# A change to a kernel

A Trainium2 kernel in raw Bass for eight cores. Each change is traced through the code before it is run; then its result is given, and at the end why.

## The inputs

From the reference program:

~~~python
kernel_name = 'mk_sandwich_d1_jaxref_4096_a152df'
def setup_inputs(seed: int = 0):
    np.random.seed(seed)
    _w = jnp.asarray
    def _L0_attn_setup():
        import jax, jax.numpy as jnp
        import numpy as np
        BH = 32
        BW = 32
        key = jax.random.key(seed)
        k1, k2, k3, k4 = jax.random.split(key, 4)
        B, S, K, N = (2, 2048, 4096, 4096)
        data = jax.random.normal(k1, (B, S, K), dtype=jnp.float32)
        weight = jax.random.normal(k2, (N, K), dtype=jnp.float32) * 0.02
        bias = jax.random.normal(k3, (N,), dtype=jnp.float32) * 0.02
        Nb, Kb = (N // BH, K // BW)
        block_on = jax.random.uniform(k4, (Nb, Kb)) < 0.3
        mask = jnp.repeat(jnp.repeat(block_on, BH, axis=0), BW, axis=1).astype(jnp.int32)
        return {'data': data, 'mask': mask, 'weight': weight, 'bias': bias}
    _L0_attn_in = _L0_attn_setup()
    def _L0_ffn_setup():
        import jax, jax.numpy as jnp
        import numpy as np
        NUM_EXPERTS = 4
        HIDDEN = 4096
        RANK = 8
        ALPHA = 8.0
        SCALE = ALPHA / RANK
        key = jax.random.key(seed)
        ks = jax.random.split(key, 6)
        B, T, H, E, R = (4, 4096, HIDDEN, NUM_EXPERTS, RANK)
        x = jax.random.normal(ks[0], (B, T, H), dtype=jnp.float32)
        W_up = jax.random.normal(ks[1], (H, H), dtype=jnp.float32) / np.sqrt(H)
        gate_w = jax.random.normal(ks[2], (E, H), dtype=jnp.float32) / np.sqrt(H)
        expert_bias = jnp.zeros((E,), dtype=jnp.float32)
        lora_A = jax.random.normal(ks[3], (E, R, H), dtype=jnp.float32) / np.sqrt(H)
        lora_B = jax.random.normal(ks[4], (E, H, R), dtype=jnp.float32) * 0.01
        return {'x': x, 'W_up': W_up, 'gate_w': gate_w, 'expert_bias': expert_bias, 'lora_A': lora_A, 'lora_B': lora_B}
    _L0_ffn_in = _L0_ffn_setup()
    _d = {
        "L0_attn_data": _L0_attn_in["data"],
        "L0_attn_mask": _L0_attn_in["mask"],
        "L0_attn_weight": _L0_attn_in["weight"],
        "L0_attn_bias": _L0_attn_in["bias"],
        "L0_ffn_W_up": _L0_ffn_in["W_up"],
        "L0_ffn_gate_w": _L0_ffn_in["gate_w"],
        "L0_ffn_expert_bias": _L0_ffn_in["expert_bias"],
        "L0_ffn_lora_A": _L0_ffn_in["lora_A"],
        "L0_ffn_lora_B": _L0_ffn_in["lora_B"],
    }
    _x0 = _d["L0_attn_data"]
    _d["L0_attn_data"] = jax.random.normal(jax.random.fold_in(jax.random.key(seed), 1), (1, 8192, 4096), dtype=_x0.dtype)
    del _x0
    return _d
~~~

## The kernel

This version passes the check below.

~~~python
import numpy as np
import ml_dtypes
from contextlib import ExitStack
import concourse.bass as bass
import concourse.mybir as mybir
from concourse.bass_utils import run_bass_kernel_spmd
F32 = mybir.dt.float32
BF16 = mybir.dt.bfloat16
I32 = mybir.dt.int32
AF = mybir.ActivationFunctionType
ALU = mybir.AluOpType
AX = mybir.AxisListType
D = 4096
T = 1024
TC = 8
KC = 32
JN = 16
NS = 256
HALF = 2048
NCORES = 8
CK = 8
CW = CK * NS
NCH = JN * KC // CK
RING = 12
FIRST = [(0, 0), (1, 0), (0, 1), (1, 1), (2, 0), (2, 1)] + [(j, i) for i in range(2, 5) for j in range(3)] + \
    [(0, 5), (1, 5), (0, 6), (2, 5), (1, 6), (0, 7), (2, 6), (1, 7), (2, 7)]
LAST = [(13, 0), (14, 0), (13, 1), (14, 1), (15, 0), (15, 1)] + [(j, i) for i in range(2, 8) for j in (13, 14, 15)]
ATTN = [(j, i) for j in range(JN) for i in range(TC)]
FFN = FIRST + [(j, i) for j in range(3, 13) for i in range(TC)] + LAST
NB = len(ATTN)
POS = {(3, j, i): s for s, (j, i) in enumerate(ATTN)}
POS.update({(5, j, i): NB + s for s, (j, i) in enumerate(FFN)})
TILE_END = [max(POS[3 if t < JN else 5, t % JN, i] for i in range(TC)) + 1 for t in range(2 * JN)]
TILE_HEAD = [min(POS[3 if t < JN else 5, t % JN, i] for i in range(TC)) for t in range(2 * JN)]
ROW_END = [max(POS[5, j, i] for j in range(JN)) for i in range(TC)]
TR_A = [5, 7, 10, 13, 16, 19, 21, 24]
TR_B = [6, 8, 11, 14, 17, 20, 22, 25]
SQ_A = [0, 0, 0, 9, 12, 15, 18, 21]
SQ_B = [0, 0, 0, 10, 13, 16, 19, 22]
GATE = [7, 9, 12, 15, 18, 21, 23, 26]
def build_program():
    nc = bass.Bass("TRN2", target_bir_lowering=False, dynamic_dma_scratch_size=4096)
    i_x = nc.dram_tensor("x", [T, D], F32, kind="ExternalInput").ap()
    i_mw = nc.dram_tensor("mw", [NCH, 128, CW], I32, kind="ExternalInput").ap()
    i_bw = nc.dram_tensor("bw", [NCH, 128, CW], F32, kind="ExternalInput").ap()
    i_bu = nc.dram_tensor("bu", [NCH, 128, CW], F32, kind="ExternalInput").ap()
    i_ag = nc.dram_tensor("agh", [128, 32 * 36], F32, kind="ExternalInput").ap()
    i_bb = nc.dram_tensor("bb", [32, D], F32, kind="ExternalInput").ap()
    i_bias = nc.dram_tensor("bias", [1, D], F32, kind="ExternalInput").ap()
    i_eb = nc.dram_tensor("ebias", [1, 4], F32, kind="ExternalInput").ap()
    i_id = nc.dram_tensor("ident", [128, 128], BF16, kind="ExternalInput").ap()
    i_g = nc.dram_tensor("gmat", [128, 128], BF16, kind="ExternalInput").ap()
    i_tw = nc.dram_tensor("tiew", [1, 4], F32, kind="ExternalInput").ap()
    d_xmid = nc.dram_tensor("xmid", [T, D], F32, kind="Internal").ap()
    o_y = nc.dram_tensor("y", [T, D], F32, kind="ExternalOutput").ap()
    with ExitStack() as st:
        sb = lambda n, s, d: st.enter_context(nc.sbuf_tensor(n, s, d))
        psum = lambda n, s, d: st.enter_context(nc.psum_tensor(n, s, d))
        sem = lambda n: st.enter_context(nc.semaphore(n))
        fm = sb("fm", [128, KC * 1024], BF16)
        mo = sb("mo", [128, TC * 4096], BF16)
        wr = sb("wr", [128, RING * CW], BF16)
        stage = sb("stage", [128, 4 * CW], F32)
        agb = sb("agb", [128, 32 * 36], BF16)
        zfm = sb("zfm", [128, T], BF16)
        biasb = sb("biasb", [128, 2 * NS], BF16)
        bbj = sb("bbj", [128, 3 * NS], BF16)
        identb = sb("identb", [128, 128], BF16)
        gmatb = sb("gmatb", [128, 128], BF16)
        psj = sb("psj", [128, 4 * 64], BF16)
        bm = sb("bm", [128, 4 * 64], BF16)
        acc = sb("acc", [128, 2 * 128], F32)
        junk = sb("junk", [128, NS], BF16)
        bnst = sb("bnst", [128, 8 * 6], F32)
        bnmv = sb("bnmv", [128, 2 * 4], F32)
        rq1 = sb("rq1", [128, 2 * 4], F32)
        st2 = sb("st2", [128, 6 * 8], F32)
        st3 = sb("st3", [128, 8 * 6], F32)
        st4 = sb("st4", [128, 8 * 7], F32)
        hs3 = sb("hs3", [128, 8 * 4], F32)
        lg = sb("lg", [128, 4], F32)
        lgm = sb("lgm", [128, 2], F32)
        ohm = sb("ohm", [128, 8], F32)
        zpb = sb("zpb", [128, 32], BF16)
        ebias_b = sb("ebias_b", [128, 4], F32)
        tiew_b = sb("tiew_b", [128, 4], F32)
        epsv = sb("epsv", [128, 1], F32)
        pm = [psum("pm%d" % b, [128, 512], F32) for b in range(4)]
        pt = [psum("pt%d" % b, [128, 1024], BF16) for b in range(2)]
        pk = [psum("pk%d" % b, [128, 512], F32) for b in range(2)]
        d_const = [sem("d_const%d" % n) for n in range(2)]
        d_eb = [sem("d_eb%d" % n) for n in range(2)]
        d_ag = sem("d_ag")
        d_bias = [sem("d_bias%d" % n) for n in range(2)]
        d_bb = [sem("d_bb%d" % n) for n in range(3)]
        d_x = [sem("d_x%d" % n) for n in range(8)]
        d_mask = [sem("d_mask%d" % n) for n in range(4)]
        d_w = [sem("d_w%d" % n) for n in range(RING)]
        d_xr = [sem("d_xr%d" % n) for n in range(4)]
        d_xm = [sem("d_xm%d" % n) for n in range(4)]
        d_xf = [sem("d_xf%d" % n) for n in range(4)]
        d_y = [sem("d_y%d" % n) for n in range(4)]
        v_k = sem("v_k")
        v_bn = sem("v_bn")
        v_r1 = sem("v_r1")
        v_seg = sem("v_seg")
        v_bm = sem("v_bm")
        v_wm = sem("v_wm")
        v_ev = sem("v_ev")
        v_s2 = sem("v_s2")
        v_s3 = sem("v_s3")
        v_s4 = sem("v_s4")
        v_res = sem("v_res")
        v_n3 = sem("v_n3")
        v_gate = sem("v_gate")
        v_zt = sem("v_zt")
        v_y = sem("v_y")
        a_sd1 = sem("a_sd1")
        a_n1 = sem("a_n1")
        a_tev = sem("a_tev")
        a_q = sem("a_q")
        a_sd2 = sem("a_sd2")
        a_sd3 = sem("a_sd3")
        a_sd4 = sem("a_sd4")
        a_sq3 = sem("a_sq3")
        a_ev = sem("a_ev")
        a_xc = sem("a_xc")
        t_tr = sem("t_tr")
        t_g = sem("t_g")
        t_mm = sem("t_mm")
        t_z = sem("t_z")
        t_zt = sem("t_zt")
        mof = mo[:, :].bitcast(F32)
        stagei = stage[:, :].bitcast(I32)
        fm_v = fm[:, :].rearrange("p (kc t) -> p kc t", t=1024)
        xin = lambda c: mof[:, (c % 4) * 4096:(c % 4 + 1) * 4096]
        xh1 = lambda c: wr[:, (8 + 2 * (c % 2)) * CW:(10 + 2 * (c % 2)) * CW]
        slot = lambda q: wr[:, (q % RING) * CW:(q % RING + 1) * CW]
        mslot = lambda q: stagei[:, (q % 4) * CW:(q % 4 + 1) * CW]
        xhalf = lambda i, h: stage[:, (i % 2) * 4096 + h * HALF:(i % 2) * 4096 + (h + 1) * HALF]
        mohalf = lambda i, h: mo[:, i * 4096 + h * HALF:i * 4096 + (h + 1) * HALF]
        moblk = lambda j, i: mo[:, i * 4096 + j * NS:i * 4096 + (j + 1) * NS]
        accs = lambda j, i: acc[:, i * 16 + j:i * 16 + j + 1]
        accq = lambda j, i: acc[:, 128 + i * 16 + j:128 + i * 16 + j + 1]
        acc_v = acc[:, :].rearrange("p (s i j) -> p s i j", s=2, j=16)
        SUM, SQ, VAR, SD, R, C = range(6)
        s2 = lambda f, i, n: st2[:, f * 8 + i:f * 8 + i + n]
        s3 = lambda f, i: st3[:, i * 6 + f:i * 6 + f + 1]
        s4 = lambda f, i: st4[:, i * 7 + f:i * 7 + f + 1]
        LN2_SET = [(0, 1), (1, 1), (2, 1), (3, 5)]
        w_cnt = lambda q: 16 * (q // RING + 1)
        def sync_prog(e):
            e.dma_start(out=identb[:, :], in_=i_id[:, :]).then_inc(d_const[0], 16)
            def load_x(c):
                for h in range(2):
                    if c >= 4:
                        e.wait_ge(a_n1, c - 3)
                    e.dma_start(out=xin(c)[:, h * HALF:(h + 1) * HALF],
                                in_=i_x[c * 128:(c + 1) * 128, h * HALF:(h + 1) * HALF]
                                ).then_inc(d_x[(c % 4) * 2 + h], 16)
            def load_mask(q):
                if q >= 4:
                    e.wait_ge(v_seg, q - 3)
                e.dma_start(out=mslot(q), in_=i_mw[q, :, :]).then_inc(d_mask[q % 4], 16)
            for c in range(4):
                load_x(c)
            e.dma_start(out=gmatb[:, :], in_=i_g[:, :]).then_inc(d_const[1], 16)
            for c in range(4, 8):
                load_mask(c - 4)
                load_x(c)
            for q in range(4, NCH):
                load_mask(q)
            for i in range(TC):
                for h in range(2):
                    s = (i % 2) * 2 + h
                    if i < 2:
                        e.wait_ge(v_seg, NCH - 3 + s)
                    else:
                        e.wait_ge(v_n3, 2 * (i - 2) + h + 1)
                        e.wait_ge(a_sq3, 2 * (i - 2) + h + 1)
                        e.wait_ge(d_xm[s], 16 * (i // 2))
                    e.dma_start(out=xhalf(i, h),
                                in_=i_x[i * 128:(i + 1) * 128, h * HALF:(h + 1) * HALF]).then_inc(d_xr[s], 16)
            def load_xmid(i):
                for h in range(2):
                    s = (i % 2) * 2 + h
                    e.wait_ge(d_xm[s], 16 * (i // 2 + 1))
                    if i < 2:
                        e.wait_ge(v_n3, 2 * (i + 6) + h + 1)
                        e.wait_ge(a_sq3, 2 * (i + 6) + h + 1)
                        e.wait_ge(d_xm[s], 16 * 4)
                    else:
                        e.wait_ge(d_y[s], 16 * (i // 2))
                    e.dma_start(out=xhalf(i, h),
                                in_=d_xmid[i * 128:(i + 1) * 128, h * HALF:(h + 1) * HALF]).then_inc(d_xf[s], 16)
            load_xmid(0)
            load_xmid(1)
            for i in range(TC):
                for h in range(2):
                    e.wait_ge(v_y, 2 * i + h + 1)
                    e.dma_start(out=o_y[i * 128:(i + 1) * 128, h * HALF:(h + 1) * HALF],
                                in_=xhalf(i, h)).then_inc(d_y[(i % 2) * 2 + h], 16)
                if i + 2 < TC:
                    load_xmid(i + 2)
            for s in range(4):
                e.wait_ge(d_y[s], 16 * 4)
                e.wait_ge(d_xm[s], 16 * 4)
        def gpsimd_prog(e):
            def load_w(t, c):
                q = 4 * t + c
                src = i_bw if t < JN else i_bu
                if t >= 3:
                    e.wait_ge(t_mm, TILE_END[t - 3])
                e.dma_start(out=slot(q), in_=src[q % NCH, :, :]).then_inc(d_w[q % RING], 16)
            def load_bias(j):
                if j >= 2:
                    e.wait_ge(v_ev, TILE_END[j - 2])
                e.dma_start(out=biasb[:, (j % 2) * NS:(j % 2 + 1) * NS],
                            in_=i_bias[0:1, j * NS:(j + 1) * NS].broadcast_to([128, NS])
                            ).then_inc(d_bias[j % 2], 16)
            def load_bb(j):
                if j >= 3:
                    e.wait_ge(t_mm, TILE_END[JN + j - 3])
                e.dma_start(out=bbj[0:32, (j % 3) * NS:(j % 3 + 1) * NS],
                            in_=i_bb[:, j * NS:(j + 1) * NS]).then_inc(d_bb[j % 3], 16)
            load_bias(0)
            load_bias(1)
            for c in range(4):
                e.wait_ge(d_x[((c + 3) % 4) * 2 + 1], 16 * ((c + 3) // 4 + 1))
                load_w(0, c)
            e.dma_start(out=agb[:, :], in_=i_ag[:, :]).then_inc(d_ag, 16)
            e.wait_ge(d_x[7], 32)
            for c in range(4):
                load_w(1, c)
            for c in range(4):
                e.wait_ge(t_tr, 4 * 7 if c < 2 else 4 * 8)
                load_w(2, c)
            e.wait_ge(v_k, 4)
            for j in range(3):
                load_bb(j)
            for t in range(3, 2 * JN):
                for c in range(4):
                    load_w(t, c)
                if 2 <= t - 1 < JN:
                    load_bias(t - 1)
                if t - JN >= 3:
                    load_bb(t - JN)
        def tensor_prog(e):
            def transposes(n, src, groups):
                for g in groups:
                    seq = 4 * n + g
                    if seq >= 2:
                        e.wait_ge(a_tev, seq - 1)
                    for u in range(8):
                        kc = g * 8 + u
                        ins = e.transpose(pt[g % 2][:, u * 128:(u + 1) * 128],
                                          src[:, kc * 128:(kc + 1) * 128], identb[:, :])
                    ins.then_inc(t_tr, 1)
            def mask_groups(q):
                e.wait_ge(v_seg, q + 1)
                if q >= 2:
                    e.wait_ge(v_bm, q - 1)
                e.matmul(pk[q % 2][:, 0:64], gmatb[:, :], psj[:, (q % 4) * 64:(q % 4 + 1) * 64],
                         start=True, stop=True).then_inc(t_g, 1)
            def acc_chunk(bank, t, i, c, stop):
                for u in range(CK):
                    k = c * CK + u
                    ins = e.matmul(bank[:, 0:NS], fm[:, k * 1024 + i * 128:k * 1024 + (i + 1) * 128],
                                   slot(4 * t + c)[:, u * NS:(u + 1) * NS],
                                   start=(k == 0), stop=(stop and k == KC - 1))
                return ins
            def bank_free(s):
                if s >= 4:
                    if s - 4 < NB:
                        e.wait_ge(v_ev, s - 3)
                    else:
                        e.wait_ge(a_ev, 2 * (s - 4 - NB) + 2)
            def attn_block(j, i):
                s = POS[3, j, i]
                bank_free(s)
                for c in range(4):
                    if s == TILE_HEAD[j]:
                        e.wait_ge(v_wm, 4 * j + c + 1)
                    ins = acc_chunk(pm[s % 4], j, i, c, True)
                ins.then_inc(t_mm, 1)
            def gates(i):
                e.wait_ge(a_tev, 32 + 4 * i + 4)
                if i >= 2:
                    e.wait_ge(v_zt, i - 1)
                for k in range(KC):
                    ins = e.matmul(pk[i % 2][:, 0:36], fm[:, k * 1024 + i * 128:k * 1024 + (i + 1) * 128],
                                   agb[:, k * 36:(k + 1) * 36], start=(k == 0), stop=(k == KC - 1))
                ins.then_inc(t_z, 1)
            def z_transpose(i):
                e.wait_ge(v_gate, 6 * i + 6)
                e.transpose(pk[i % 2][:, :].bitcast(BF16)[0:32, 512:640], zpb[:, :], identb[:, :]).then_inc(t_zt, 1)
            def ffn_block(j, i):
                s = POS[5, j, i]
                t = JN + j
                bank_free(s)
                for c in range(4):
                    if s == TILE_HEAD[t]:
                        e.wait_ge(d_w[(4 * t + c) % RING], w_cnt(4 * t + c))
                    acc_chunk(pm[s % 4], t, i, c, False)
                    if j == 0 and c == 1:
                        z_transpose(i)
                if j == 0:
                    e.wait_ge(v_zt, i + 1)
                if s == TILE_HEAD[t]:
                    e.wait_ge(d_bb[j % 3], 16 * (j // 3 + 1))
                e.matmul(pm[s % 4][:, 0:NS], zfm[:, i * 128:(i + 1) * 128],
                         bbj[:, (j % 3) * NS:(j % 3 + 1) * NS], start=False, stop=True).then_inc(t_mm, 1)
            e.wait_ge(d_const[0], 16)
            for c in range(5):
                e.wait_ge(a_n1, c + 1)
                transposes(c, xh1(c), range(4))
            e.wait_ge(d_const[1], 16)
            mask_groups(0)
            e.wait_ge(a_n1, 6)
            transposes(5, xh1(5), range(4))
            mask_groups(1)
            e.wait_ge(a_n1, 7)
            transposes(6, xh1(6), range(4))
            e.wait_ge(a_tev, 16)
            for c in range(4):
                if c == 1:
                    mask_groups(2)
                    e.wait_ge(a_n1, 8)
                    transposes(7, xh1(7), range(4))
                if c == 2:
                    mask_groups(3)
                e.wait_ge(v_wm, c + 1)
                for i in range(4):
                    ins = acc_chunk(pm[i], 0, i, c, True)
                    if c == 3:
                        ins.then_inc(t_mm, 1)
            mask_groups(4)
            e.wait_ge(a_tev, 32)
            for j in range(JN):
                for i in range(TC):
                    if j == 0 and i < 4:
                        continue
                    attn_block(j, i)
                    if j == 0 and i < 7:
                        mask_groups(i + 1)
                    elif i % 2 == 0 and j + 1 < JN:
                        mask_groups(4 * (j + 1) + i // 2)
                    if j == JN - 1:
                        for r in range(TC):
                            mid_tensor(e, r, i, transposes, gates)
            for n, (j, i) in enumerate(FFN):
                ffn_block(j, i)
                for r in range(TC):
                    mid_tensor(e, r, 8 + n, transposes, gates)
        def mid_tensor(e, r, p, transposes, gates):
            if p == TR_A[r]:
                e.wait_ge(v_n3, 2 * r + 1)
                transposes(TC + r, mo[:, r * 4096:(r + 1) * 4096], (0, 1))
            if p == TR_B[r]:
                e.wait_ge(v_n3, 2 * r + 2)
                transposes(TC + r, mo[:, r * 4096:(r + 1) * 4096], (2, 3))
            if p == GATE[r]:
                if r == 0:
                    e.wait_ge(d_ag, 16)
                    e.wait_ge(v_bm, NCH)
                gates(r)
        def vector_prog(e):
            def ln1(c):
                for h in range(2):
                    e.wait_ge(d_x[(c % 4) * 2 + h], 16 * (c // 4 + 1))
                    for u in range(4):
                        n = 4 * h + u
                        e.bn_stats(bnst[:, 6 * n:6 * n + 6], xin(c)[:, n * 512:(n + 1) * 512]).then_inc(v_bn, 1)
                b = c % 4
                e.wait_ge(v_bn, 9 * c + 8)
                e.bn_aggr(bnmv[:, 2 * b:2 * b + 2], bnst[:, :]).then_inc(v_bn, 1)
                e.wait_ge(a_sd1, c + 1)
                e.reciprocal(rq1[:, 2 * b:2 * b + 1], bnmv[:, 2 * b + 1:2 * b + 2]).then_inc(v_r1, 1)
                e.wait_ge(v_r1, 2 * c + 1)
                e.scalar_tensor_tensor(rq1[:, 2 * b + 1:2 * b + 2], in0=bnmv[:, 2 * b:2 * b + 1], scalar=-1.0,
                                       in1=rq1[:, 2 * b:2 * b + 1], op0=ALU.mult, op1=ALU.mult).then_inc(v_r1, 1)
            def mask_sum(q):
                e.wait_ge(d_mask[q % 4], 16 * (q // 4 + 1))
                if q >= 4:
                    e.wait_ge(t_g, q - 3)
                with nc.allow_low_precision(reason="a block sum of mask ints is compared with zero"):
                    e.tensor_reduce(out=psj[:, (q % 4) * 64:(q % 4 + 1) * 64],
                                    in_=mslot(q).rearrange("p (g w) -> p g w", w=32),
                                    axis=AX.X, op=ALU.add).then_inc(v_seg, 1)
            def mask_apply(q):
                b = bm[:, (q % 4) * 64:(q % 4 + 1) * 64]
                e.wait_ge(t_g, q + 1)
                if q >= 4:
                    e.wait_ge(v_wm, q - 3)
                e.tensor_single_scalar(out=b, in_=pk[q % 2][:, 0:64], scalar=0.0, op=ALU.is_gt).then_inc(v_bm, 1)
                e.wait_ge(d_w[q % RING], w_cnt(q))
                e.wait_ge(v_bm, q + 1)
                ap = slot(q).rearrange("p (g w) -> p g w", w=32)
                e.tensor_tensor(out=ap, in0=ap, in1=b.unsqueeze(2).broadcast_to([128, 64, 32]),
                                op=ALU.mult).then_inc(v_wm, 1)
            def evict(j, i):
                s = POS[3, j, i]
                if i == 0:
                    e.wait_ge(d_bias[j % 2], 16 * (j // 2 + 1))
                e.wait_ge(t_mm, s + 1)
                e.scalar_tensor_tensor(out=moblk(j, i), in0=pm[s % 4][:, 0:NS], scalar=1.0,
                                       in1=biasb[:, (j % 2) * NS:(j % 2 + 1) * NS],
                                       op0=ALU.mult, op1=ALU.add, accum_out=accs(j, i)).then_inc(v_ev, 1)
            def ln2(g):
                i, n = LN2_SET[g]
                e.wait_ge(v_ev, POS[3, JN - 1, i + n - 1] + 1)
                e.wait_ge(a_q, POS[3, JN - 1, i + n - 1] + 1)
                e.reduce_sum(st2[:, 0:16].rearrange("p (f i) -> p f i", i=8)[:, :, i:i + n],
                             acc_v[:, :, i:i + n, :], axis=AX.X).then_inc(v_s2, 1)
                e.wait_ge(v_s2, 4 * g + 1)
                e.tensor_mul(s2(VAR, i, n), s2(SUM, i, n), s2(SUM, i, n)).then_inc(v_s2, 1)
                e.wait_ge(v_s2, 4 * g + 2)
                e.scalar_tensor_tensor(s2(VAR, i, n), in0=s2(SQ, i, n), scalar=float(D), in1=s2(VAR, i, n),
                                       op0=ALU.mult, op1=ALU.subtract).then_inc(v_s2, 1)
            def ln2_r(g):
                i, n = LN2_SET[g]
                e.wait_ge(a_sd2, g + 1)
                e.reciprocal(s2(R, i, n), s2(SD, i, n)).then_inc(v_s2, 1)
            def residual(i, h):
                n = (i % 2) * 2 + h
                e.wait_ge(d_xr[n], 16 * (i // 2 + 1))
                e.wait_ge(v_s2, 4 * min(i, 3) + 4)
                e.scalar_tensor_tensor(out=xhalf(i, h), in0=mohalf(i, h), scalar=s2(R, i, 1),
                                       in1=xhalf(i, h), op0=ALU.mult, op1=ALU.add,
                                       accum_out=hs3[:, 4 * i + h:4 * i + h + 1]).then_inc(v_res, 1)
            def ln3(i):
                e.wait_ge(v_res, 2 * i + 2)
                e.wait_ge(a_sq3, 2 * i + 2)
                e.reduce_sum(st3[:, i * 6:i * 6 + 2], hs3[:, 4 * i:4 * i + 4].rearrange("p (f h) -> p f h", h=2),
                             axis=AX.X).then_inc(v_s3, 1)
                e.wait_ge(v_s3, 5 * i + 1)
                e.tensor_mul(s3(VAR, i), s3(SUM, i), s3(SUM, i)).then_inc(v_s3, 1)
                e.wait_ge(v_s3, 5 * i + 2)
                e.scalar_tensor_tensor(s3(VAR, i), in0=s3(SQ, i), scalar=float(D), in1=s3(VAR, i),
                                       op0=ALU.mult, op1=ALU.subtract).then_inc(v_s3, 1)
                e.tensor_scalar(s3(C, i), s3(SUM, i), 1.0 / D, None, ALU.mult).then_inc(v_s3, 1)
            def ln3_r(i):
                e.wait_ge(a_sd3, i + 1)
                e.reciprocal(s3(R, i), s3(SD, i)).then_inc(v_s3, 1)
            def apply3(i):
                e.wait_ge(v_s3, 5 * i + 5)
                for h in range(2):
                    e.tensor_scalar(out=mohalf(i, h), in0=xhalf(i, h), scalar1=s3(C, i),
                                    scalar2=s3(R, i), op0=ALU.subtract,
                                    op1=ALU.mult).then_inc(v_n3, 1)
            def gate(i):
                b = 6 * i
                z = pk[i % 2]
                e.wait_ge(t_z, i + 1)
                e.tensor_add(lg[:, :], z[:, 32:36], ebias_b[:, :]).then_inc(v_gate, 1)
                e.wait_ge(v_gate, b + 1)
                e.reduce_max(lgm[:, 0:1], lg[:, :], axis=AX.X).then_inc(v_gate, 1)
                e.wait_ge(v_gate, b + 2)
                e.scalar_tensor_tensor(ohm[:, 0:4], in0=lg[:, :], scalar=lgm[:, 0:1], in1=tiew_b[:, :],
                                       op0=ALU.is_ge, op1=ALU.mult).then_inc(v_gate, 1)
                e.wait_ge(v_gate, b + 3)
                e.reduce_max(lgm[:, 1:2], ohm[:, 0:4], axis=AX.X).then_inc(v_gate, 1)
                e.wait_ge(v_gate, b + 4)
                e.tensor_scalar(ohm[:, 4:8], ohm[:, 0:4], lgm[:, 1:2], None, ALU.is_equal).then_inc(v_gate, 1)
                e.wait_ge(v_gate, b + 5)
                if i >= 1:
                    e.wait_ge(t_zt, i)
                e.tensor_tensor(out=zpb[:, :].rearrange("p (x r) -> p x r", r=8),
                                in0=z[:, 0:32].rearrange("p (x r) -> p x r", r=8),
                                in1=ohm[:, 4:8].unsqueeze(2).broadcast_to([128, 4, 8]),
                                op=ALU.mult).then_inc(v_gate, 1)
            def z_copy(i):
                e.wait_ge(t_zt, i + 1)
                e.tensor_copy(out=zfm[0:32, i * 128:(i + 1) * 128],
                              in_=pk[i % 2][:, :].bitcast(BF16)[0:32, 512:640]).then_inc(v_zt, 1)
            def c2_all():
                e.wait_ge(v_s2, 16)
                e.scalar_tensor_tensor(s2(C, 0, 8), in0=s2(SUM, 0, 8), scalar=-1.0 / D, in1=s2(R, 0, 8),
                                       op0=ALU.mult, op1=ALU.mult).then_inc(v_s2, 1)
            def ln4(i):
                b = 6 * i
                e.wait_ge(a_ev, 2 * (ROW_END[i] - NB) + 2)
                e.reduce_sum(st4[:, i * 7:i * 7 + 2], acc_v[:, :, i, :], axis=AX.X).then_inc(v_s4, 1)
                e.wait_ge(v_s4, b + 1)
                e.tensor_mul(s4(VAR, i), s4(SUM, i), s4(SUM, i)).then_inc(v_s4, 1)
                e.wait_ge(v_s4, b + 2)
                e.scalar_tensor_tensor(s4(VAR, i), in0=s4(SQ, i), scalar=float(D), in1=s4(VAR, i),
                                       op0=ALU.mult, op1=ALU.subtract).then_inc(v_s4, 1)
                e.wait_ge(a_sd4, i + 1)
                e.reciprocal(s4(R, i), s4(SD, i)).then_inc(v_s4, 1)
                e.wait_ge(v_s4, b + 4)
                e.scalar_tensor_tensor(s4(C, i), in0=s4(SUM, i), scalar=-1.0 / D, in1=s4(R, i),
                                       op0=ALU.mult, op1=ALU.mult).then_inc(v_s4, 1)
                e.wait_ge(v_s4, b + 5)
                e.wait_ge(v_s2, 17)
                e.tensor_add(s4(C + 1, i), s4(C, i), s2(C, i, 1)).then_inc(v_s4, 1)
            def final(i):
                for h in range(2):
                    e.wait_ge(a_xc, 2 * i + h + 1)
                    e.scalar_tensor_tensor(out=xhalf(i, h), in0=mohalf(i, h), scalar=s4(R, i),
                                           in1=xhalf(i, h), op0=ALU.mult, op1=ALU.add).then_inc(v_y, 1)
            e.memset(epsv[:, :], 1e-5).then_inc(v_k, 1)
            e.memset(zfm[:, :], 0.0).then_inc(v_k, 1)
            e.memset(bbj[:, :], 0.0).then_inc(v_k, 1)
            e.memset(psj[:, :], 0.0).then_inc(v_k, 1)
            e.wait_ge(v_k, 4)
            for c in range(TC):
                ln1(c)
                if c >= 4:
                    mask_sum(c - 4)
                if c >= 5:
                    mask_apply(c - 5)
            mask_apply(3)
            mask_sum(4)
            e.wait_ge(a_n1, TC)
            for j in range(JN - 1):
                for i in range(TC):
                    evict(j, i)
                    q = 4 * (j + 1) + (i + 1) // 2
                    if i % 2 == 0:
                        mask_apply(q)
                    elif q < NCH:
                        mask_sum(q)
            J = JN - 1
            e.wait_ge(d_eb[0], 16)
            e.wait_ge(d_eb[1], 16)
            evict(J, 0)
            ln2(0)
            ln2_r(0)
            residual(0, 0)
            evict(J, 1)
            residual(0, 1)
            evict(J, 2)
            ln2(1)
            ln2_r(1)
            ln3(0)
            ln3_r(0)
            apply3(0)
            residual(1, 0)
            ln2(2)
            evict(J, 3)
            residual(1, 1)
            ln2_r(2)
            evict(J, 4)
            ln3(1)
            ln3_r(1)
            evict(J, 5)
            apply3(1)
            evict(J, 6)
            evict(J, 7)
            gate(0)
            ln2(3)
            residual(2, 0)
            ln2_r(3)
            z_copy(0)
            residual(2, 1)
            ln3(2)
            gate(1)
            ln3_r(2)
            z_copy(1)
            apply3(2)
            residual(3, 0)
            residual(3, 1)
            ln3(3)
            ln3_r(3)
            apply3(3)
            for i in range(4, TC + 2):
                if i < TC:
                    residual(i, 0)
                    residual(i, 1)
                gate(i - 2)
                z_copy(i - 2)
                if i < TC:
                    ln3(i)
                    ln3_r(i)
                    apply3(i)
            c2_all()
            for i in range(TC):
                ln4(i)
                final(i)
        def scalar_prog(e):
            def sqrt(sm, cnt, dst, src, done):
                e.wait_ge(sm, cnt)
                e.activation(dst, src, AF.Sqrt, bias=epsv[:, 0:1], scale=1.0 / (D * D)).then_inc(done, 1)
            def tev(n, i, groups):
                for g in groups:
                    e.wait_ge(t_tr, 4 * n + g + 1)
                    e.copy(out=fm_v[:, g * 8:(g + 1) * 8, i * 128:(i + 1) * 128],
                           in_=pt[g % 2][:, :].rearrange("p (a b) -> p a b", b=128)).then_inc(a_tev, 1)
            def square(j, i):
                s = POS[3, j, i]
                e.wait_ge(v_ev, s + 1)
                if s >= 1:
                    e.wait_ge(a_q, s)
                e.activation(junk[:, :], moblk(j, i), AF.Square, accum_out=accq(j, i)).then_inc(a_q, 1)
            def sqrt2(g):
                i, n = LN2_SET[g]
                sqrt(v_s2, 4 * g + 3, s2(SD, i, n), s2(VAR, i, n), a_sd2)
            def sqrt3(i):
                sqrt(v_s3, 5 * i + 3, s3(SD, i), s3(VAR, i), a_sd3)
            def sq3(i, h):
                n = (i % 2) * 2 + h
                e.wait_ge(v_res, 2 * i + h + 1)
                e.dma_start(out=d_xmid[i * 128:(i + 1) * 128, h * HALF:(h + 1) * HALF],
                            in_=xhalf(i, h)).then_inc(d_xm[n], 16)
                e.activation(mohalf(i, h), xhalf(i, h), AF.Square,
                             accum_out=hs3[:, 4 * i + 2 + h:4 * i + 3 + h]).then_inc(a_sq3, 1)
            def ffn_evict(n):
                j, i = FFN[n]
                s = NB + n
                e.wait_ge(t_mm, s + 1)
                e.activation(out=moblk(j, i), in_=pm[s % 4][:, 0:NS], func=AF.Identity,
                             accum_out=accs(j, i)).then_inc(a_ev, 1)
                if n == 0:
                    e.wait_ge(a_q, NB)
                else:
                    e.wait_ge(a_ev, 2 * n)
                e.activation(out=junk[:, :], in_=pm[s % 4][:, 0:NS], func=AF.Square,
                             accum_out=accq(j, i)).then_inc(a_ev, 1)
            def close(i):
                sqrt(v_s4, 6 * i + 3, s4(SD, i), s4(VAR, i), a_sd4)
                e.wait_ge(v_s4, 6 * i + 6)
                for h in range(2):
                    e.wait_ge(d_xf[(i % 2) * 2 + h], 16 * (i // 2 + 1))
                    e.activation(xhalf(i, h), xhalf(i, h), AF.Identity, bias=s4(C + 1, i), scale=1.0).then_inc(a_xc, 1)
            e.dma_start(out=ebias_b[:, :], in_=i_eb.broadcast_to([128, 4])).then_inc(d_eb[0], 16)
            e.dma_start(out=tiew_b[:, :], in_=i_tw.broadcast_to([128, 4])).then_inc(d_eb[1], 16)
            e.wait_ge(v_k, 1)
            for c in range(TC):
                b = c % 4
                e.wait_ge(v_bn, 9 * c + 9)
                e.activation(bnmv[:, 2 * b + 1:2 * b + 2], bnmv[:, 2 * b + 1:2 * b + 2], AF.Sqrt,
                             bias=epsv[:, 0:1], scale=1.0).then_inc(a_sd1, 1)
                e.wait_ge(v_r1, 2 * c + 2)
                if c >= 2:
                    e.wait_ge(t_tr, 4 * (c - 1))
                e.activation(xh1(c), xin(c), AF.Identity, bias=rq1[:, 2 * b + 1:2 * b + 2],
                             scale=rq1[:, 2 * b:2 * b + 1]).then_inc(a_n1, 1)
                if c >= 1:
                    tev(c - 1, c - 1, range(4))
            tev(TC - 1, TC - 1, range(4))
            for j in range(JN - 1):
                for i in range(TC):
                    square(j, i)
            J = JN - 1
            square(J, 0)
            sqrt2(0)
            sq3(0, 0)
            square(J, 1)
            sq3(0, 1)
            square(J, 2)
            sqrt2(1)
            sqrt3(0)
            sq3(1, 0)
            sqrt2(2)
            square(J, 3)
            tev(TC, 0, (0, 1))
            sq3(1, 1)
            square(J, 4)
            sqrt3(1)
            tev(TC, 0, (2, 3))
            square(J, 5)
            square(J, 6)
            square(J, 7)
            sqrt2(3)
            tev(TC + 1, 1, (0, 1))
            sq3(2, 0)
            for n in range(len(FFN)):
                p = 8 + n
                ffn_evict(n)
                for i in range(1, TC):
                    if i >= 2 and p == TR_A[i]:
                        tev(TC + i, i, (0, 1))
                    if p == TR_B[i]:
                        tev(TC + i, i, (2, 3))
                if p == 8:
                    sq3(2, 1)
                    sqrt3(2)
                for i in range(3, TC):
                    if p == SQ_A[i]:
                        sq3(i, 0)
                    if p == SQ_B[i]:
                        sq3(i, 1)
                        sqrt3(i)
                for i in range(TC):
                    if NB + n == ROW_END[i]:
                        close(i)
        with nc.Block() as blk:
            blk.sync(sync_prog)
            blk.tensor(tensor_prog)
            blk.vector(vector_prog)
            blk.scalar(scalar_prog)
            blk.gpsimd(gpsimd_prog)
    return nc
def _host_layout(inputs):
    x = np.asarray(inputs["L0_attn_data"], np.float32).reshape(8192, D)
    mask = np.ascontiguousarray(np.asarray(inputs["L0_attn_mask"], np.int32).T)
    WT = np.ascontiguousarray(np.asarray(inputs["L0_attn_weight"], np.float32).T)
    WU = np.ascontiguousarray(np.asarray(inputs["L0_ffn_W_up"], np.float32).T)
    def chunks(a):
        return np.ascontiguousarray(
            a.reshape(KC // CK, CK, 128, JN, NS).transpose(3, 0, 2, 1, 4).reshape(NCH, 128, CW))
    mw = chunks(mask)
    bw = chunks(WT)
    bu = chunks(WU)
    lA = np.asarray(inputs["L0_ffn_lora_A"], np.float32).reshape(32, D)
    gw = np.asarray(inputs["L0_ffn_gate_w"], np.float32)
    AG = np.concatenate([lA, gw], axis=0)
    agh = np.ascontiguousarray(
        AG.T.reshape(KC, 128, 36).transpose(1, 0, 2).reshape(128, KC * 36))
    bb = np.ascontiguousarray(
        np.asarray(inputs["L0_ffn_lora_B"], np.float32).transpose(0, 2, 1).reshape(32, D))
    bias = np.asarray(inputs["L0_attn_bias"], np.float32).reshape(1, D)
    ebias = np.asarray(inputs["L0_ffn_expert_bias"], np.float32).reshape(1, 4)
    ident = np.eye(128, dtype=ml_dtypes.bfloat16)
    gmat = np.zeros((128, 128), dtype=ml_dtypes.bfloat16)
    for g in range(4):
        gmat[g * 32:(g + 1) * 32, g * 32:(g + 1) * 32] = 1
    tiew = np.array([[4.0, 3.0, 2.0, 1.0]], dtype=np.float32)
    shared = dict(mw=mw, bw=bw, bu=bu, agh=agh, bb=bb, bias=bias, ebias=ebias,
                  ident=ident, gmat=gmat, tiew=tiew)
    in_maps = []
    for c in range(NCORES):
        m = dict(shared)
        m["x"] = np.ascontiguousarray(x[c * T:(c + 1) * T])
        in_maps.append(m)
    return in_maps
def kernel(**inputs):
    in_maps = _host_layout(inputs)
    nc = build_program()
    res = run_bass_kernel_spmd(nc, in_maps, core_ids=list(range(NCORES)))
    out = np.concatenate([np.asarray(r["y"], np.float32) for r in res.results], axis=0)
    return np.ascontiguousarray(out.reshape(1, 8192, D))
~~~

## The check

Each version is built for the chip and then run in the instruction-level simulator with its race detector on. The run must end, and the outputs must be finite and agree with the reference within bounds. A version can fail by a data race, a semaphore race, a deadlock, NaN or inf, wrong values, a read of memory that it has not written, or a refusal by the build. The simulator fills memory that was never written with NaN and refuses most reads of bytes that still belong to an earlier tile. The race detector takes semaphore waits and drains, with what follows from them, as order. Queue order serves between TensorE's matmuls and transposes, except in the row-tile case below; on another engine it does not order a compute instruction's write after an earlier compute instruction's read, whatever the distance. It also counts as data races, when nothing orders them, two engines on one PSUM bank and 32-partition quadrant, reads included; two matmuls from different row tiles of one tiling mode into one bank and quadrant; and two Pool instructions in which different Q7 cores both read or both write the same 16 partitions, the cores being counted from each operand's start partition. A wait on an engine's compute instruction covers its earlier compute instructions. Most reads of SBUF or PSUM bytes last written under another tensor's name are refused, padding included.

## Change 1, to the kernel above

~~~diff
--- before.py
+++ after.py
@@ -24,9 +24,12 @@
 RING = 12
 FIRST = [(0, 0), (1, 0), (0, 1), (1, 1), (2, 0), (2, 1)] + [(j, i) for i in range(2, 5) for j in range(3)] + \
     [(0, 5), (1, 5), (0, 6), (2, 5), (1, 6), (0, 7), (2, 6), (1, 7), (2, 7)]
-LAST = [(13, 0), (14, 0), (13, 1), (14, 1), (15, 0), (15, 1)] + [(j, i) for i in range(2, 8) for j in (13, 14, 15)]
+LAST = [(12, 0), (13, 0), (15, 0), (12, 1), (13, 1), (15, 1), (12, 2), (14, 0), (13, 2), (14, 1), (15, 2), (14, 2)] + \
+    [(j, i) for i in range(3, 8) for j in (12, 13, 14, 15)]
+XBUF = [0, 1, 2, 0, 3, 1, 4, 0, 5, 1, 2, 3, 4, 0, 5, 1]
+XUSE = [XBUF[:n].count(XBUF[n]) for n in range(16)]
 ATTN = [(j, i) for j in range(JN) for i in range(TC)]
-FFN = FIRST + [(j, i) for j in range(3, 13) for i in range(TC)] + LAST
+FFN = FIRST + [(j, i) for j in range(3, 12) for i in range(TC)] + LAST
 NB = len(ATTN)
 POS = {(3, j, i): s for s, (j, i) in enumerate(ATTN)}
 POS.update({(5, j, i): NB + s for s, (j, i) in enumerate(FFN)})
@@ -64,7 +67,7 @@
         agb = sb("agb", [128, 32 * 36], BF16)
         zfm = sb("zfm", [128, T], BF16)
         biasb = sb("biasb", [128, 2 * NS], BF16)
-        bbj = sb("bbj", [128, 3 * NS], BF16)
+        bbj = sb("bbj", [128, 4 * NS], BF16)
         identb = sb("identb", [128, 128], BF16)
         gmatb = sb("gmatb", [128, 128], BF16)
         psj = sb("psj", [128, 4 * 64], BF16)
@@ -92,14 +95,15 @@
         d_eb = [sem("d_eb%d" % n) for n in range(2)]
         d_ag = sem("d_ag")
         d_bias = [sem("d_bias%d" % n) for n in range(2)]
-        d_bb = [sem("d_bb%d" % n) for n in range(3)]
+        d_bb = [sem("d_bb%d" % n) for n in range(4)]
         d_x = [sem("d_x%d" % n) for n in range(8)]
         d_mask = [sem("d_mask%d" % n) for n in range(4)]
         d_w = [sem("d_w%d" % n) for n in range(RING)]
+        d_wl = sem("d_wl")
         d_xr = [sem("d_xr%d" % n) for n in range(4)]
         d_xm = [sem("d_xm%d" % n) for n in range(4)]
-        d_xf = [sem("d_xf%d" % n) for n in range(4)]
-        d_y = [sem("d_y%d" % n) for n in range(4)]
+        d_xf = [sem("d_xf%d" % n) for n in range(6)]
+        d_y = [sem("d_y%d" % n) for n in range(6)]
         v_k = sem("v_k")
         v_bn = sem("v_bn")
         v_r1 = sem("v_r1")
@@ -132,12 +136,16 @@
         t_zt = sem("t_zt")
         mof = mo[:, :].bitcast(F32)
         stagei = stage[:, :].bitcast(I32)
-        fm_v = fm[:, :].rearrange("p (kc t) -> p kc t", t=1024)
+        stageb = stage[:, :].bitcast(BF16)
+        fmf = fm[:, :].bitcast(F32)
         xin = lambda c: mof[:, (c % 4) * 4096:(c % 4 + 1) * 4096]
         xh1 = lambda c: wr[:, (8 + 2 * (c % 2)) * CW:(10 + 2 * (c % 2)) * CW]
-        slot = lambda q: wr[:, (q % RING) * CW:(q % RING + 1) * CW]
+        slot = lambda q: (wr[:, (q % RING) * CW:(q % RING + 1) * CW] if q < 2 * NCH - 4 else
+                          stageb[:, (q % 4) * CW:(q % 4 + 1) * CW])
         mslot = lambda q: stagei[:, (q % 4) * CW:(q % 4 + 1) * CW]
         xhalf = lambda i, h: stage[:, (i % 2) * 4096 + h * HALF:(i % 2) * 4096 + (h + 1) * HALF]
+        xfin = lambda n: (stage[:, 4096 + XBUF[n] * HALF:4096 + (XBUF[n] + 1) * HALF] if XBUF[n] < 2 else
+                          fmf[:, (XBUF[n] - 2) * HALF:(XBUF[n] - 1) * HALF])
         mohalf = lambda i, h: mo[:, i * 4096 + h * HALF:i * 4096 + (h + 1) * HALF]
         moblk = lambda j, i: mo[:, i * 4096 + j * NS:i * 4096 + (j + 1) * NS]
         accs = lambda j, i: acc[:, i * 16 + j:i * 16 + j + 1]
@@ -149,6 +157,7 @@
         s4 = lambda f, i: st4[:, i * 7 + f:i * 7 + f + 1]
         LN2_SET = [(0, 1), (1, 1), (2, 1), (3, 5)]
         w_cnt = lambda q: 16 * (q // RING + 1)
+        bslot = lambda j: 3 if j == JN - 1 else j % 3
         def sync_prog(e):
             e.dma_start(out=identb[:, :], in_=i_id[:, :]).then_inc(d_const[0], 16)
             def load_x(c):
@@ -181,37 +190,45 @@
                         e.wait_ge(d_xm[s], 16 * (i // 2))
                     e.dma_start(out=xhalf(i, h),
                                 in_=i_x[i * 128:(i + 1) * 128, h * HALF:(h + 1) * HALF]).then_inc(d_xr[s], 16)
-            def load_xmid(i):
-                for h in range(2):
-                    s = (i % 2) * 2 + h
-                    e.wait_ge(d_xm[s], 16 * (i // 2 + 1))
-                    if i < 2:
-                        e.wait_ge(v_n3, 2 * (i + 6) + h + 1)
-                        e.wait_ge(a_sq3, 2 * (i + 6) + h + 1)
-                        e.wait_ge(d_xm[s], 16 * 4)
-                    else:
-                        e.wait_ge(d_y[s], 16 * (i // 2))
-                    e.dma_start(out=xhalf(i, h),
-                                in_=d_xmid[i * 128:(i + 1) * 128, h * HALF:(h + 1) * HALF]).then_inc(d_xf[s], 16)
-            load_xmid(0)
-            load_xmid(1)
-            for i in range(TC):
-                for h in range(2):
-                    e.wait_ge(v_y, 2 * i + h + 1)
-                    e.dma_start(out=o_y[i * 128:(i + 1) * 128, h * HALF:(h + 1) * HALF],
-                                in_=xhalf(i, h)).then_inc(d_y[(i % 2) * 2 + h], 16)
-                if i + 2 < TC:
-                    load_xmid(i + 2)
+            for n in range(16):
+                i, h = n // 2, n % 2
+                e.wait_ge(v_y, n + 1)
+                e.dma_start(out=o_y[i * 128:(i + 1) * 128, h * HALF:(h + 1) * HALF],
+                            in_=xfin(n)).then_inc(d_y[XBUF[n]], 16)
+            for b in range(6):
+                e.wait_ge(d_y[b], 16 * XBUF.count(b))
             for s in range(4):
-                e.wait_ge(d_y[s], 16 * 4)
                 e.wait_ge(d_xm[s], 16 * 4)
         def gpsimd_prog(e):
             def load_w(t, c):
                 q = 4 * t + c
                 src = i_bw if t < JN else i_bu
+                if t == 2 * JN - 1:
+                    if c == 0:
+                        e.wait_ge(d_xm[0], 16 * 4)
+                        e.wait_ge(d_xm[1], 16 * 4)
+                        e.wait_ge(v_n3, 14)
+                        e.wait_ge(a_sq3, 14)
+                    e.dma_start(out=slot(q), in_=src[q % NCH, :, :]).then_inc(d_wl, 16)
+                    return
                 if t >= 3:
                     e.wait_ge(t_mm, TILE_END[t - 3])
                 e.dma_start(out=slot(q), in_=src[q % NCH, :, :]).then_inc(d_w[q % RING], 16)
+            def load_xmid(n):
+                i, h = n // 2, n % 2
+                b = XBUF[n]
+                if XUSE[n] > 0:
+                    e.wait_ge(d_y[b], 16 * XUSE[n])
+                elif b < 2:
+                    e.wait_ge(v_n3, 16)
+                    e.wait_ge(a_sq3, 16)
+                    e.wait_ge(d_xm[2 + b], 16 * 4)
+                else:
+                    e.wait_ge(t_mm, ROW_END[b - 2] + 1)
+                    e.wait_ge(t_z, b - 1)
+                e.wait_ge(d_xm[(i % 2) * 2 + h], 16 * (i // 2 + 1))
+                e.dma_start(out=xfin(n), in_=d_xmid[i * 128:(i + 1) * 128, h * HALF:(h + 1) * HALF]
+                            ).then_inc(d_xf[b], 16)
             def load_bias(j):
                 if j >= 2:
                     e.wait_ge(v_ev, TILE_END[j - 2])
@@ -219,10 +236,11 @@
                             in_=i_bias[0:1, j * NS:(j + 1) * NS].broadcast_to([128, NS])
                             ).then_inc(d_bias[j % 2], 16)
             def load_bb(j):
-                if j >= 3:
+                if 3 <= j < JN - 1:
                     e.wait_ge(t_mm, TILE_END[JN + j - 3])
-                e.dma_start(out=bbj[0:32, (j % 3) * NS:(j % 3 + 1) * NS],
-                            in_=i_bb[:, j * NS:(j + 1) * NS]).then_inc(d_bb[j % 3], 16)
+                b = bslot(j)
+                e.dma_start(out=bbj[0:32, b * NS:(b + 1) * NS],
+                            in_=i_bb[:, j * NS:(j + 1) * NS]).then_inc(d_bb[b], 16)
             load_bias(0)
             load_bias(1)
             for c in range(4):
@@ -238,13 +256,18 @@
             e.wait_ge(v_k, 4)
             for j in range(3):
                 load_bb(j)
-            for t in range(3, 2 * JN):
+            for t in list(range(3, 2 * JN - 3)) + [2 * JN - 1, 2 * JN - 3, 2 * JN - 2]:
+                if t == 2 * JN - 3:
+                    load_xmid(0)
+                    load_xmid(1)
                 for c in range(4):
                     load_w(t, c)
-                if 2 <= t - 1 < JN:
+                if t <= JN:
                     load_bias(t - 1)
                 if t - JN >= 3:
                     load_bb(t - JN)
+            for n in range(2, 16):
+                load_xmid(n)
         def tensor_prog(e):
             def transposes(n, src, groups):
                 for g in groups:
@@ -265,7 +288,7 @@
             def acc_chunk(bank, t, i, c, stop):
                 for u in range(CK):
                     k = c * CK + u
-                    ins = e.matmul(bank[:, 0:NS], fm[:, k * 1024 + i * 128:k * 1024 + (i + 1) * 128],
+                    ins = e.matmul(bank[:, 0:NS], fm[:, i * 4096 + k * 128:i * 4096 + (k + 1) * 128],
                                    slot(4 * t + c)[:, u * NS:(u + 1) * NS],
                                    start=(k == 0), stop=(stop and k == KC - 1))
                 return ins
@@ -288,7 +311,7 @@
                 if i >= 2:
                     e.wait_ge(v_zt, i - 1)
                 for k in range(KC):
-                    ins = e.matmul(pk[i % 2][:, 0:36], fm[:, k * 1024 + i * 128:k * 1024 + (i + 1) * 128],
+                    ins = e.matmul(pk[i % 2][:, 0:36], fm[:, i * 4096 + k * 128:i * 4096 + (k + 1) * 128],
                                    agb[:, k * 36:(k + 1) * 36], start=(k == 0), stop=(k == KC - 1))
                 ins.then_inc(t_z, 1)
             def z_transpose(i):
@@ -300,16 +323,19 @@
                 bank_free(s)
                 for c in range(4):
                     if s == TILE_HEAD[t]:
-                        e.wait_ge(d_w[(4 * t + c) % RING], w_cnt(4 * t + c))
+                        if j == JN - 1:
+                            e.wait_ge(d_wl, 16 * 4)
+                        else:
+                            e.wait_ge(d_w[(4 * t + c) % RING], w_cnt(4 * t + c))
                     acc_chunk(pm[s % 4], t, i, c, False)
                     if j == 0 and c == 1:
                         z_transpose(i)
                 if j == 0:
                     e.wait_ge(v_zt, i + 1)
                 if s == TILE_HEAD[t]:
-                    e.wait_ge(d_bb[j % 3], 16 * (j // 3 + 1))
+                    e.wait_ge(d_bb[bslot(j)], 16 if j == JN - 1 else 16 * (j // 3 + 1))
                 e.matmul(pm[s % 4][:, 0:NS], zfm[:, i * 128:(i + 1) * 128],
-                         bbj[:, (j % 3) * NS:(j % 3 + 1) * NS], start=False, stop=True).then_inc(t_mm, 1)
+                         bbj[:, bslot(j) * NS:(bslot(j) + 1) * NS], start=False, stop=True).then_inc(t_mm, 1)
             e.wait_ge(d_const[0], 16)
             for c in range(5):
                 e.wait_ge(a_n1, c + 1)
@@ -497,8 +523,8 @@
             def final(i):
                 for h in range(2):
                     e.wait_ge(a_xc, 2 * i + h + 1)
-                    e.scalar_tensor_tensor(out=xhalf(i, h), in0=mohalf(i, h), scalar=s4(R, i),
-                                           in1=xhalf(i, h), op0=ALU.mult, op1=ALU.add).then_inc(v_y, 1)
+                    e.scalar_tensor_tensor(out=xfin(2 * i + h), in0=mohalf(i, h), scalar=s4(R, i),
+                                           in1=xfin(2 * i + h), op0=ALU.mult, op1=ALU.add).then_inc(v_y, 1)
             e.memset(epsv[:, :], 1e-5).then_inc(v_k, 1)
             e.memset(zfm[:, :], 0.0).then_inc(v_k, 1)
             e.memset(bbj[:, :], 0.0).then_inc(v_k, 1)
@@ -585,8 +611,7 @@
             def tev(n, i, groups):
                 for g in groups:
                     e.wait_ge(t_tr, 4 * n + g + 1)
-                    e.copy(out=fm_v[:, g * 8:(g + 1) * 8, i * 128:(i + 1) * 128],
-                           in_=pt[g % 2][:, :].rearrange("p (a b) -> p a b", b=128)).then_inc(a_tev, 1)
+                    e.copy(out=fm[:, i * 4096 + g * 1024:i * 4096 + (g + 1) * 1024], in_=pt[g % 2][:, :]).then_inc(a_tev, 1)
             def square(j, i):
                 s = POS[3, j, i]
                 e.wait_ge(v_ev, s + 1)
@@ -621,8 +646,8 @@
                 sqrt(v_s4, 6 * i + 3, s4(SD, i), s4(VAR, i), a_sd4)
                 e.wait_ge(v_s4, 6 * i + 6)
                 for h in range(2):
-                    e.wait_ge(d_xf[(i % 2) * 2 + h], 16 * (i // 2 + 1))
-                    e.activation(xhalf(i, h), xhalf(i, h), AF.Identity, bias=s4(C + 1, i), scale=1.0).then_inc(a_xc, 1)
+                    e.wait_ge(d_xf[XBUF[2 * i + h]], 16 * (XUSE[2 * i + h] + 1))
+                    e.activation(xfin(2 * i + h), xfin(2 * i + h), AF.Identity, bias=s4(C + 1, i), scale=1.0).then_inc(a_xc, 1)
             e.dma_start(out=ebias_b[:, :], in_=i_eb.broadcast_to([128, 4])).then_inc(d_eb[0], 16)
             e.dma_start(out=tiew_b[:, :], in_=i_tw.broadcast_to([128, 4])).then_inc(d_eb[1], 16)
             e.wait_ge(v_k, 1)
~~~

### Trace

**Step 1. The diff, hunk by hunk.**
- `LAST`, `FFN`: tile j=12 joins the closing group, and (15,*) comes before (14,*). `XBUF` and `XUSE` are new (buffer and earlier-use count per output half).
- `bbj` goes from 3 to 4 slots.
- Semaphores: `d_bb` 4, new `d_wl`, `d_xf` 6, `d_y` 6.
- `stageb` and `fmf` are new views and `fm_v` goes. `slot(q)` for q >= 124 lies in `stage`. `xfin(n)` lies in the upper half of `stage` or in `fm`.
- `bslot(j)`: j=15 takes slot 3.
- Sync loses `load_xmid` and keeps the 16 output DMAs.
- Pool: tile 31 has its own path in `load_w`; `load_xmid(n)` is new; load order is 3..28, 31, 29, 30.
- Tensor: `fm` is indexed row-major (i*4096 + k*128); `d_wl` and `bslot` waits.
- Vector `final`, Scalar `tev` and `close` follow the new views.

**Step 2. Block order.** `FFN` holds FIRST 24, then 9*8 = 72, then LAST 12 + 20 = 32, so 128. The 12 listed pairs give rows 0, 1 and 2 each j = 12, 13, 15, 14 once. In LAST the tile heads are (12,0) at index 0, (13,0) at 1, (15,0) at 2 and (14,0) at 7. Row ends are at 7, 9, 11, then 15, 19, 23, 27, 31, which ascend, so `close(i)`, `ln4(i)` and `final(i)` run in the same row order on Scalar and Vector.

**Step 3. fm layout.** `tev` writes `fm[:, i * 4096 + g * 1024:...]` from `pt`, whose block u holds kc = g*8+u. Then i*4096 + kc*128 is what `acc_chunk` and `gates` read. g=3, u=7 gives kc=31, ending at 4096. Each row is contiguous and rows do not overlap. Does rewriting row i for the second norm meet attention reads? The copy waits on `t_tr`, and that transpose follows the attention blocks of that row on the Tensor queue, where matmuls complete in program order. The old per-row order carries over.

**Step 4. Tile 31 in `stage`.** q = 124..127 give (q % 4)*2048 = 0..6144 in bf16, ending at 8192, which is f32 columns 0..4095: exactly `xhalf` of even rows. Last users there are row 6: the xmid store (`d_xm[0]`, `d_xm[1]` at 64, four rows each), `apply3(6)` (`v_n3` 14) and the Square (`a_sq3` 14). All four waits stand at c == 0, and the Pool queue issues c = 1..3 behind them. `d_xr` and `v_res` for row 6 follow from those. Even rows never touch this range again, since `final` and `close` now use `xfin`. Tensor waits `d_wl` for 16*4, the full sum of four DMAs, so no partial count can satisfy it.

**Step 5. wr ring.** Does skipping d_w for q >= 124 shift a count? q up to 123 keeps q//12 + 1, and 124..127 would have been the last increments of their slots. Tile 28 waits TILE_END[25], 29 waits TILE_END[26] and 30 waits TILE_END[27]; tiles 25..27 (j = 9..11) keep their positions before LAST. Issuing 31 ahead of 29 disturbs neither.

**Step 6. bbj.** Slot 3 is covered by `e.memset(bbj[:, :], 0.0)`, and Pool waits `v_k` 4 before any `load_bb`. j=15 has no wait and needs none: slot 3 has one user. j=12 is the fifth use of slot 0, so 16*5 = 80, matching j // 3 + 1. j = 13 and 14 follow the same count. The bias condition `t <= JN` gives load_bias 2..15, as before.

**Step 7. xfin buffers.** b = 0, 1 are f32 4096..8191, the odd-row halves. First use waits `v_n3` 16, `a_sq3` 16 and `d_xm[2 + b]` 64: the last readers of row 7. b = 2..5 are `fmf` pieces of 2048 f32 = 4096 bf16, exactly `fm` rows 0..3. The wait is `t_mm` at ROW_END[b-2]+1, where `t_mm` rises in POS order. Gates of row b-2 are covered by `t_z` >= b-1. Other rows being multiplied do not touch those bytes. This holds only because of the new layout; the two agree.

**Step 8. Reuse and semaphores.** By XBUF: buffer 0 has n = 0, 3, 7, 13; 1 has 1, 5, 9, 15; 2 has 2, 10; 3 has 4, 11; 4 has 6, 12; 5 has 8, 14. XUSE[3] = 1, so `load_xmid(3)` waits `d_y[0]` 16; XUSE[13] = 3 waits 48. A reload starts after the output DMA, which follows `v_y`, `a_xc` and the preceding `d_xf`, so increments on each `d_xf` and `d_y` are chained. `close` waits 16*(XUSE+1). Sync ends on 16 * XBUF.count(b): 64, 64, 32, 32, 32, 32. The DRAM read of xmid waits the matching `d_xm` at 16 * (i // 2 + 1), and those increments are chained through the `d_xr` reloads.

**Step 9. Can it deadlock?** Pool at tile 31 waits for row 6, finished in the first FFN blocks, with tiles up to 28 already issued; `load_xmid(0)` and (1) wait for row 7, likewise early. Then 29 and 30 are issued. `load_xmid(2)` needs ROW_END[0], for which every tile is now queued. `close(0)` uses n = 0, 1. `close(1)` needs n=3, which needs y0, which needs only `close(0)` and `final(0)`. n=4 waits ROW_END[1] and `close(2)` comes after the evict of ROW_END[2]; n=6 and n=8 are similar. Late case: n=13 needs y7 from row 3, n=15 needs y9 from row 4; `close(7)` is later than both. From n = 2 on, each buffer wait points to a smaller n or an earlier row. No cycle.

**Step 10. Space and legality.** Bytes per partition: fm 65536 + mo 65536 + wr 49152 + stage 32768 = 212992. agb 2304, zfm 2048, biasb 1024, bbj 2048, ident and gmat 512, psj and bm 1024 bring 221952. acc 1024, junk 512: 223488. bnst 192, bnmv and rq1 64, st2, st3 and st4 608, hs3 128: 224480. The remaining seven add 156: 224636. With the 4096 scratch it is 228732, against 229376 active. About 480 bytes remain, and padding the odd small tensors to 32 bytes costs about 100. It fits.

Semaphores come to 86, below the 256 on the core, of which some are reserved. The cast loads stay on Pool, which the Trainium skill's DMA page requires (casting only on SWDGE); the xmid loads are f32 to f32. `stageb` as a moving operand is bf16 with unit step, and both aliases are views of the same tensor, so no read crosses names.

**Step 11. Removed waits.** Sync's `load_xmid` waits (`v_n3`, `a_sq3`, `d_xm`, `d_y`) all reappear in Pool's version. Output DMAs still wait `v_y` n+1. `fm_v` had no other user than `tev`.

**Step 12. Weighing.** No fault was found. The riskiest new access is the xmid DMA into `fm` while Tensor is still multiplying later rows; `e.wait_ge(t_mm, ROW_END[b - 2] + 1)` with the row-major layout closes it. Next is the weight load into `stage`, closed by the four waits at c == 0. The narrow SBUF margin is the remaining doubt. The forecast is a pass.

Verdict before the run: it passes the check (chance of passing: 88 in 100).

### Result

The version passed the check. It also gave the right result on a Trainium2 chip.

## Why change 1 passed

A near version deadlocked:

~~~text
DeadlockException: Deadlock detected!
simulate(): machine quiescent with 5 timeline(s) still parked — deadlock:
  Core 0: DVE is stuck at I-10373 (EventSemaphore, just before kernel.py:430): d_bias0 (Sem105) is 16 and must be >= 32. Everything found on this core that adds to it has run; PL I-12719 (DMACopy, kernel.py:235) is the last in program order.
  Core 0: PL is stuck at I-12763 (EventSemaphore, just before kernel.py:216): t_mm (Sem183) is 19 and must be >= 24. PE I-1301 (Matmult, kernel.py:289) would add 1, but comes 35 instructions after I-1266, where PE is stuck; 236 more instructions would add to it.
[cut]
~~~

From that version to this one:

~~~diff
--- before.py
+++ after.py
@@ -263,4 +263,6 @@
                 for c in range(4):
                     load_w(t, c)
+                if t <= JN:
+                    load_bias(t - 1)
                 if t - JN >= 3:
                     load_bb(t - JN)
~~~

The easiest place to break was the rebuilt Pool loop, which now runs tiles 3..28, 31, 29, 30 and rewrites the bias condition. The line that keeps it right is `if t <= JN:` with `load_bias(t - 1)`: from t = 3 to 16 it issues biases 2..15, the same set as the old `2 <= t - 1 < JN`.

The near version lacked those two lines, so only `load_bias(0)` and `load_bias(1)` ran, and each bias semaphore stopped at 16. `evict(2, 0)` waits `16 * (j // 2 + 1)` = 32 on `d_bias[0]`. The message shows exactly that: `d_bias0` is 16, must be >= 32, and everything that adds to it has run.

The rest follows. Vector stops before `mask_sum(13)`, so `v_seg` stays 13. After block s = 18, `mask_groups(13)` needs 14, so PE likely parks there with `t_mm` at 19. Pool's tile 5 waits `TILE_END[2]` = 24.

The deciding rule comes from the code: a wait is met only if the increments issued on its semaphore reach its count. With the lines present, `load_bias(2)` waits `v_ev` 8, which the eight evictions of tile 0 supply with bias 0 alone, so no cycle forms.

The trace in hindsight. The forecast was right. Step 6 decided it: "The bias condition `t <= JN` gives load_bias 2..15, as before", which is the line the near version lacked. Step 9 did not follow the bias wait through the deadlock search.

Step 1 is false in "(15,*) comes before (14,*)": that holds for rows 0, 1 and 2 only, while rows 3 to 7 run 12, 13, 14, 15. Nothing rested on it, as step 2 recounts the heads correctly.

The space sum of 228732 bytes and the 86 semaphores recount. The pass settles the doubt in step 12 about the narrow SBUF margin: the build accepted it.

To carry over. When a load loop is reordered and its per-trip condition rewritten, list which loads it still issues and compare each semaphore's total with the largest count its consumer waits for.
